# Endpoint projection phase (`project_ends`): attention PSUM tile, its hand-off between PE and ACT, and the stage order and lags

A Trainium2 kernel in raw Bass, reviewed for correctness before it was run.

## The reference

~~~python
import numpy as np
import jax
import jax.numpy as jnp
def _softmax(x, axis=-1):
    return jax.nn.softmax(x, axis=axis)
def _gelu(x):
    return jax.nn.gelu(x, approximate=True)
def _silu(x):
    return jax.nn.silu(x)
def _sigmoid(x):
    return jax.nn.sigmoid(x)
def _layernorm(x, axis=-1, eps=1e-05):
    m = jnp.mean(x, axis=axis, keepdims=True)
    v = jnp.var(x, axis=axis, keepdims=True)
    return (x - m) / jnp.sqrt(v + eps)
def _scatter_add(tgt, idx, src, axis=0):
    return tgt.at[idx].add(src)
def _segment_sum(src, seg, n):
    return jax.ops.segment_sum(src, seg, n)
kernel_name = 'mk_gnn_preln_d4_gnn_r64_2df694'
def setup_inputs(seed: int=0):
    np.random.seed(seed)
    _w = jnp.asarray
    def _rec_inputs():
        import jax
        import jax.numpy as jnp
        _gk = jax.random.key(seed)
        x = -0.000202 + 1 * jax.random.normal(jax.random.fold_in(_gk, 1), (50000, 128), jnp.float32)
        src = jax.random.randint(jax.random.fold_in(_gk, 2), (12500,), 0, 50000, jnp.int32)
        dst = jnp.minimum((50000 * jax.random.uniform(jax.random.fold_in(_gk, 3), (12500,)) ** 2.0).astype(jnp.int32), 49999)
        _o = jnp.argsort(dst, stable=True)
        src = src[_o]
        dst = dst[_o]
        edge_attr_128 = 5.93493e-05 + 1.00006 * jax.random.normal(jax.random.fold_in(_gk, 12), (12500, 128), jnp.float32)
        return (x, src, dst, edge_attr_128)
    x, src, dst, edge_attr_128 = _rec_inputs()
    def _L0_gnn_setup():
        import jax, jax.numpy as jnp
        import numpy as np
        N_NODES = 50000
        N_EDGES = 25000
        IN_DIM = 128
        HEADS = 4
        OUT_DIM = 32
        LEAKY_SLOPE = 0.2
        BETA = 0.5
        C = 1.2
        key = jax.random.key(seed)
        k1, k2, k3, k4, k5, k6 = jax.random.split(key, 6)
        x = jax.random.normal(k1, (N_NODES, IN_DIM), dtype=jnp.float32)
        edge_index = jax.random.randint(k2, (2, N_EDGES), 0, N_NODES, dtype=jnp.int64)
        glorot = 1.0 / np.sqrt(IN_DIM)
        W = jax.random.uniform(k3, (IN_DIM, HEADS * OUT_DIM), jnp.float32, -glorot, glorot)
        att_src = jax.random.uniform(k4, (HEADS, OUT_DIM), jnp.float32, -glorot, glorot)
        att_dst = jax.random.uniform(k5, (HEADS, OUT_DIM), jnp.float32, -glorot, glorot)
        bias = jnp.zeros((HEADS * OUT_DIM,), jnp.float32)
        return {'x': x, 'edge_index': edge_index, 'W': W, 'att_src': att_src, 'att_dst': att_dst, 'bias': bias}
    _L0_gnn_all = _L0_gnn_setup()
    _L0_gnn_in = {k: v for k, v in _L0_gnn_all.items() if k in ('W', 'att_src', 'att_dst', 'bias')}
    del _L0_gnn_all
    def _L1_gnn_setup():
        import jax, jax.numpy as jnp
        import numpy as np
        N_NODES = 50000
        N_EDGES = 9375
        HIDDEN = 128
        N_GRAPHS = 32
        key = jax.random.key(seed)
        ks = jax.random.split(key, 8)
        x = jax.random.normal(ks[0], (N_NODES, HIDDEN), dtype=jnp.float32)
        edge_index = jax.random.randint(ks[1], (2, N_EDGES), 0, N_NODES, dtype=jnp.int64)
        edge_attr = jax.random.normal(ks[2], (N_EDGES, HIDDEN), dtype=jnp.float32)
        u = jax.random.normal(ks[3], (N_GRAPHS, HIDDEN), dtype=jnp.float32)
        batch = jax.random.randint(ks[4], (N_NODES,), 0, N_GRAPHS, dtype=jnp.int64)
        s1 = 1.0 / np.sqrt(2 * HIDDEN)
        s2 = 1.0 / np.sqrt(HIDDEN)
        W1 = jax.random.uniform(ks[5], (2 * HIDDEN, HIDDEN), jnp.float32, -s1, s1)
        b1 = jnp.zeros((HIDDEN,), jnp.float32)
        W2 = jax.random.uniform(ks[6], (HIDDEN, HIDDEN), jnp.float32, -s2, s2)
        b2 = jnp.zeros((HIDDEN,), jnp.float32)
        return {'x': x, 'edge_index': edge_index, 'edge_attr': edge_attr, 'u': u, 'batch': batch, 'W1': W1, 'b1': b1, 'W2': W2, 'b2': b2}
    _L1_gnn_all = _L1_gnn_setup()
    _L1_gnn_in = {k: v for k, v in _L1_gnn_all.items() if k in ('u', 'W1', 'b1', 'W2', 'b2')}
    del _L1_gnn_all
    def _L2_gnn_setup():
        import jax, jax.numpy as jnp
        import numpy as np
        N_NODES = 100000
        N_EDGES = 25000
        IN_CH = 128
        OUT_CH = 128
        key = jax.random.key(seed)
        k1, k2, k3, k4 = jax.random.split(key, 4)
        x = jax.random.normal(k1, (N_NODES, IN_CH), dtype=jnp.float32)
        edge_index = jax.random.randint(k2, (2, N_EDGES), 0, N_NODES, dtype=jnp.int64)
        bound = 1.0 / np.sqrt(IN_CH)
        W = jax.random.uniform(k3, (OUT_CH, IN_CH), minval=-bound, maxval=bound, dtype=jnp.float32)
        b = jax.random.uniform(k4, (OUT_CH,), minval=-bound, maxval=bound, dtype=jnp.float32)
        return {'x': x, 'edge_index': edge_index, 'W': W, 'b': b}
    _L2_gnn_all = _L2_gnn_setup()
    _L2_gnn_in = {k: v for k, v in _L2_gnn_all.items() if k in ('W', 'b')}
    del _L2_gnn_all
    def _L3_gnn_setup():
        import jax, jax.numpy as jnp
        import numpy as np
        N = 50000
        E = 12500
        IN_DIM = 128
        HID = 64
        HEADS = 4
        OUT_DIM = 128
        def _gat_conv(x, src, dst, W, a_src, a_dst, bias, heads, out_ch):
            n = x.shape[0]
            h = (x @ W).reshape(n, heads, out_ch)
            alpha_s = jnp.einsum('nhc,hc->nh', h, a_src)
            alpha_d = jnp.einsum('nhc,hc->nh', h, a_dst)
            e = jax.nn.leaky_relu(alpha_s[src] + alpha_d[dst], 0.2)
            m = jax.ops.segment_max(e, dst, num_segments=n)
            m = jnp.where(jnp.isfinite(m), m, 0.0)
            ex = jnp.exp(e - m[dst])
            denom = jax.ops.segment_sum(ex, dst, num_segments=n)
            alpha = ex / denom[dst]
            out = jax.ops.segment_sum(alpha[:, :, None] * h[src], dst, num_segments=n)
            return out.reshape(n, heads * out_ch) + bias
        key = jax.random.key(seed)
        ks = jax.random.split(key, 12)
        s = lambda fan: 1.0 / np.sqrt(fan)
        return {'features': jax.random.normal(ks[0], (N, IN_DIM), jnp.float32), 'edge_index': jax.random.randint(ks[1], (2, E), 0, N, jnp.int64), 'W1': jax.random.normal(ks[2], (IN_DIM, HEADS * HID), jnp.float32) * s(IN_DIM), 'att_src1': jax.random.normal(ks[3], (HEADS, HID), jnp.float32) * s(HID), 'att_dst1': jax.random.normal(ks[4], (HEADS, HID), jnp.float32) * s(HID), 'bias1': jnp.zeros((HEADS * HID,), jnp.float32), 'W2': jax.random.normal(ks[5], (HEADS * HID, OUT_DIM), jnp.float32) * s(HEADS * HID), 'att_src2': jax.random.normal(ks[6], (1, OUT_DIM), jnp.float32) * s(OUT_DIM), 'att_dst2': jax.random.normal(ks[7], (1, OUT_DIM), jnp.float32) * s(OUT_DIM), 'bias2': jnp.zeros((OUT_DIM,), jnp.float32)}
    _L3_gnn_all = _L3_gnn_setup()
    _L3_gnn_in = {k: v for k, v in _L3_gnn_all.items() if k in ('W1', 'att_src1', 'att_dst1', 'bias1', 'W2', 'att_src2', 'att_dst2', 'bias2')}
    del _L3_gnn_all
    return {'x': x, 'src': src, 'dst': dst, 'edge_attr_128': edge_attr_128, 'L0_gnn_W': _L0_gnn_in['W'], 'L0_gnn_att_src': _L0_gnn_in['att_src'], 'L0_gnn_att_dst': _L0_gnn_in['att_dst'], 'L0_gnn_bias': _L0_gnn_in['bias'], 'L1_gnn_u': _L1_gnn_in['u'], 'L1_gnn_W1': _L1_gnn_in['W1'], 'L1_gnn_b1': _L1_gnn_in['b1'], 'L1_gnn_W2': _L1_gnn_in['W2'], 'L1_gnn_b2': _L1_gnn_in['b2'], 'L2_gnn_W': _L2_gnn_in['W'], 'L2_gnn_b': _L2_gnn_in['b'], 'L3_gnn_W1': _L3_gnn_in['W1'], 'L3_gnn_att_src1': _L3_gnn_in['att_src1'], 'L3_gnn_att_dst1': _L3_gnn_in['att_dst1'], 'L3_gnn_bias1': _L3_gnn_in['bias1'], 'L3_gnn_W2': _L3_gnn_in['W2'], 'L3_gnn_att_src2': _L3_gnn_in['att_src2'], 'L3_gnn_att_dst2': _L3_gnn_in['att_dst2'], 'L3_gnn_bias2': _L3_gnn_in['bias2']}
def reference(x, src, dst, edge_attr_128, L0_gnn_W, L0_gnn_att_src, L0_gnn_att_dst, L0_gnn_bias, L1_gnn_u, L1_gnn_W1, L1_gnn_b1, L1_gnn_W2, L1_gnn_b2, L2_gnn_W, L2_gnn_b, L3_gnn_W1, L3_gnn_att_src1, L3_gnn_att_dst1, L3_gnn_bias1, L3_gnn_W2, L3_gnn_att_src2, L3_gnn_att_dst2, L3_gnn_bias2):
    import jax
    import jax.numpy as jnp
    def _L0_gnn_ref(x, edge_index, W, att_src, att_dst, bias):
        import jax, jax.numpy as jnp
        import numpy as np
        N_NODES = 50000
        N_EDGES = 25000
        IN_DIM = 128
        HEADS = 4
        OUT_DIM = 32
        LEAKY_SLOPE = 0.2
        BETA = 0.5
        C = 1.2
        N = x.shape[0]
        H, D = att_src.shape
        loop = jnp.arange(N, dtype=edge_index.dtype)
        src = jnp.concatenate([edge_index[0], loop])
        dst = jnp.concatenate([edge_index[1], loop])
        xp = (x @ W).reshape(N, H, D)
        a_src = jnp.einsum('nhd,hd->nh', xp, att_src)
        a_dst = jnp.einsum('nhd,hd->nh', xp, att_dst)
        alpha = jax.nn.leaky_relu(a_src[src] + a_dst[dst], LEAKY_SLOPE)
        amax = jax.ops.segment_max(alpha, dst, num_segments=N)
        e = jnp.exp(alpha - amax[dst])
        denom = jax.ops.segment_sum(e, dst, num_segments=N)
        w = e / (denom[dst] + 1e-16)
        msg = xp[src] * w[:, :, None]
        out = jax.ops.segment_sum(msg, dst, num_segments=N).reshape(N, H * D)
        z = out + bias
        return BETA * z + (C - BETA) * (z * jax.nn.sigmoid(z))
    def _L1_gnn_ref(x, edge_index, edge_attr, u, batch, W1, b1, W2, b2):
        import jax, jax.numpy as jnp
        import numpy as np
        N_NODES = 50000
        N_EDGES = 9375
        HIDDEN = 128
        N_GRAPHS = 32
        col = edge_index[1]
        agg = jax.ops.segment_sum(edge_attr, col, num_segments=x.shape[0])
        combined = jnp.concatenate([x, agg], axis=1)
        h = jax.nn.relu(combined @ W1 + b1)
        return h @ W2 + b2
    def _L2_gnn_ref(x, edge_index, W, b):
        import jax, jax.numpy as jnp
        import numpy as np
        N_NODES = 100000
        N_EDGES = 25000
        IN_CH = 128
        OUT_CH = 128
        n = x.shape[0]
        src, dst = (edge_index[0], edge_index[1])
        agg = jax.ops.segment_sum(x[src], dst, num_segments=n)
        ones_e = jnp.ones((edge_index.shape[1],), dtype=x.dtype)
        neighbor_count = jax.ops.segment_sum(ones_e, dst, num_segments=n)
        neighbor_count = jnp.maximum(neighbor_count, 1.0)[:, None]
        agg = (x + agg) / (1.0 + neighbor_count)
        out = agg @ W.T + b
        return jax.nn.leaky_relu(out, negative_slope=0.2)
    def _L3_gnn_ref(features, edge_index, W1, att_src1, att_dst1, bias1, W2, att_src2, att_dst2, bias2):
        import jax, jax.numpy as jnp
        import numpy as np
        N = 50000
        E = 12500
        IN_DIM = 128
        HID = 64
        HEADS = 4
        OUT_DIM = 128
        def _gat_conv(x, src, dst, W, a_src, a_dst, bias, heads, out_ch):
            n = x.shape[0]
            h = (x @ W).reshape(n, heads, out_ch)
            alpha_s = jnp.einsum('nhc,hc->nh', h, a_src)
            alpha_d = jnp.einsum('nhc,hc->nh', h, a_dst)
            e = jax.nn.leaky_relu(alpha_s[src] + alpha_d[dst], 0.2)
            m = jax.ops.segment_max(e, dst, num_segments=n)
            m = jnp.where(jnp.isfinite(m), m, 0.0)
            ex = jnp.exp(e - m[dst])
            denom = jax.ops.segment_sum(ex, dst, num_segments=n)
            alpha = ex / denom[dst]
            out = jax.ops.segment_sum(alpha[:, :, None] * h[src], dst, num_segments=n)
            return out.reshape(n, heads * out_ch) + bias
        n = features.shape[0]
        loops = jnp.arange(n, dtype=edge_index.dtype)
        src = jnp.concatenate([edge_index[0], loops])
        dst = jnp.concatenate([edge_index[1], loops])
        act = lambda v: jax.nn.leaky_relu(v, 0.2)
        x = _gat_conv(features, src, dst, W1, att_src1, att_dst1, bias1, HEADS, HID)
        x = act(x)
        x = _gat_conv(x, src, dst, W2, att_src2, att_dst2, bias2, 1, OUT_DIM)
        x = act(x)
        return x + features
    edge_index = jnp.stack([src, dst])
    batch0 = jnp.zeros((50000,), jnp.int32)
    h = jnp.maximum(_layernorm(x, axis=-1), 0.0)
    x = x + _L0_gnn_ref(h, edge_index, L0_gnn_W, L0_gnn_att_src, L0_gnn_att_dst, L0_gnn_bias)
    h = jnp.maximum(_layernorm(x, axis=-1), 0.0)
    x = x + _L1_gnn_ref(h, edge_index, edge_attr_128, L1_gnn_u, batch0, L1_gnn_W1, L1_gnn_b1, L1_gnn_W2, L1_gnn_b2)
    h = jnp.maximum(_layernorm(x, axis=-1), 0.0)
    x = x + _L2_gnn_ref(h, edge_index, L2_gnn_W, L2_gnn_b)
    h = jnp.maximum(_layernorm(x, axis=-1), 0.0)
    x = x + _L3_gnn_ref(h, edge_index, L3_gnn_W1, L3_gnn_att_src1, L3_gnn_att_dst1, L3_gnn_bias1, L3_gnn_W2, L3_gnn_att_src2, L3_gnn_att_dst2, L3_gnn_bias2)
    return x
_drawn_inputs = setup_inputs
def setup_inputs(seed=0):
    import zlib
    import numpy as np
    out = dict(_drawn_inputs(seed))
    spreads = {'L0_gnn_bias': (0.0, 0.1),
     'L1_gnn_b1': (0.0, 0.1),
     'L1_gnn_b2': (0.0, 0.1),
     'L3_gnn_bias1': (0.0, 0.281),
     'L3_gnn_bias2': (0.0, 0.1)}
    factors = {'L0_gnn_att_src': 8.0,
     'L0_gnn_att_dst': 57.467,
     'L3_gnn_att_src1': 22.556,
     'L3_gnn_att_dst1': 64.0,
     'L3_gnn_att_src2': 25.527,
     'L3_gnn_att_dst2': 64.0}
    for name, (base, spread) in spreads.items():
        noise = np.random.default_rng([zlib.crc32(name.encode()), seed]).standard_normal(out[name].shape)
        drawn = base * np.exp(spread * noise) if base else spread * noise
        out[name] = jnp.asarray(drawn.astype(out[name].dtype))
    for name, factor in factors.items():
        out[name] = (out[name] * factor).astype(out[name].dtype)
    return out
~~~

## The kernel before

This version deadlocked:

~~~text
DeadlockException: Deadlock detected!
simulate(): machine quiescent with 41 timeline(s) still parked — deadlock:
  core 0 I-3428: parked on SemWait { wait: SyncWait { sync_type: semaphore, id: 177, ant_name: Some("p0_gathered_dst1"), wait_mode: sem_ge_imm, wait_value: Some(128), wait_reg: None }, receive_overhead_ns: 0 }
  core 0 I-3628: parked on SemWait { wait: SyncWait { sync_type: semaphore, id: 187, ant_name: Some("p0_src_ready"), wait_mode: sem_ge_imm, wait_value: Some(2), wait_reg: None }, receive_overhead_ns: 8 }
  core 0 I-3945: parked on SemWait { wait: SyncWait { sync_type: semaphore, id: 191, ant_name: Some("p0_mm_done"), wait_mode: sem_ge_imm, wait_value: Some(1), wait_reg: None }, receive_overhead_ns: 4 }
  core 0 I-4196: parked on DeviceAcquire { device: Engine { engine: PE, component: WAIT_STAGE }, role: OTHER, parts: DeviceParts { mask: 65535, mode: 0 } }
  core 0 I-4196: parked on SemWait { wait: SyncWait { sync_type: semaphore, id: 190, ant_name: Some("p0_ht_ready"), wait_mode: sem_ge_imm, wait_value: Some(1), wait_reg: None }, receive_overhead_ns: 29 }
  core 0 I-4197: parked on DeviceAcquire { device: Engine { engine: PE, component: WAIT_STAGE }, role: OTHER, parts: DeviceParts { mask: 65535, mode: 0 } }
  core 0 I-4198: parked on DeviceAcquire { device: Engine { engine: PE, component: WAIT_STAGE }, role: OTHER, parts: DeviceParts { mask: 65535, mode: 0 } }
[cut]
~~~

Parts that the change does not touch are left out, as marked.

~~~python
from contextlib import ExitStack
import concourse.bass as bass
from concourse import mybir
F32 = mybir.dt.float32
I32 = mybir.dt.int32
ALU = mybir.AluOpType
ACT = mybir.ActivationFunctionType
AX = mybir.AxisListType.X
P = 128
D = 128
TG = 4
NS = 4
GROUP = P * TG
EPS = 1e-5
SLOPE = 0.2
BIG = 1e30
def past(eng, sem, value):
    if isinstance(value, int) and value <= 0:
        return
    eng.wait_ge(sem, value)
class Chain:
    def __init__(self, eng, sem):
# ... lines 23 to 92 left out
def load_weights(nc, ctx, a):
    w = Net()
    def sb(name, shape, dt=F32):
        return ctx.enter_context(nc.sbuf_tensor(name, shape, dt))
# ... lines 97 to 118 left out
    with ExitStack() as tmp:
        att = [tmp.enter_context(nc.sbuf_tensor(f"att{k}", [P, n], F32))
               for k, n in enumerate((D, D, C3 * P, C3 * P, D, D))]
        prod = tmp.enter_context(nc.sbuf_tensor("prod", [P, 8, C3 * P], F32))
        w2t = tmp.enter_context(nc.psum_tensor("w2t", [P, D], F32))
        loaded = tmp.enter_context(nc.semaphore("weights_loaded"))
        ident_step = tmp.enter_context(nc.semaphore("ident_step"))
        prod_ready = tmp.enter_context(nc.semaphore("prod_ready"))
        w2_turned = tmp.enter_context(nc.semaphore("w2_turned"))
# ... lines 128 to 180 left out
def dense_pass(nc, w, x_dram, tables, out_dram):
    t2_dram, t3_dram, t4_dram = tables
    N = x_dram.shape[0]
# ... lines 184 to 188 left out
    with ExitStack() as ctx:
        def sb(name, shape, dt=F32):
            return [ctx.enter_context(nc.sbuf_tensor(f"d_{name}{s}", shape, dt)) for s in range(NS)]
        def pb(name, shape):
            return [ctx.enter_context(nc.psum_tensor(f"d_{name}{s}", shape, F32)) for s in range(NS)]
        def sem(name):
            return ctx.enter_context(nc.semaphore("d_" + name))
        def banks(pa):
            return pa[:, :, :].rearrange("p t n -> p (t n)").rearrange("p (b t n) -> p b t n", b=2, t=TG)
        X = sb("x", [P, TG, D])
# ... lines 199 to 202 left out
        XH = sb("xh", [P, TG, D])
        OUT = sb("out", [P, TG, D])
        H = sb("h", [P, TG, D])
        HT = sb("ht", [P, TG, P])
# ... lines 207 to 214 left out
        G = sb("g", [P, TG, D + 2])
        Z4 = sb("z4", [P, TG, D])
        L4 = sb("l4", [P, TG, D])
        ST = [sb(f"st{k}", [P, TG, 6]) for k in range(4)]
        MV = [sb(f"mv{k}", [P, TG, 2]) for k in range(4)]
        VE = [sb(f"ve{k}", [P, TG]) for k in range(4)]
        RS = [sb(f"rs{k}", [P, TG]) for k in range(4)]
        NM = [sb(f"nm{k}", [P, TG]) for k in range(4)]
        PA = pb("pa", [P, TG, 2 * D])
        PT = [banks(pa)[:, 0] for pa in PA]
        PB = [banks(pa)[:, 1] for pa in PA]
# ... lines 226 to 271 left out
        def _(pool):
            chain = Chain(pool, pool_step)
            def rstd(k):
                def stage(u, s, r):
                    pool.wait_ge(stats_ready[k], u + 1)
                    layer_rstd(chain, MV[k][s], VE[k][s][:, :], RS[k][s][:, :], w.half[:, :])\
                        .then_inc(rstd_ready[k], 1)
                return stage
            def add_b1(u, s, r):
# ... lines 281 to 300 left out
        def _(act):
            chain = Chain(act, None)
            def turn(k):
                def stage(u, s, r):
                    act.wait_ge(turned[k], u + 1)
                    act.activation(HT[s][:, :, :], PT[s][:, :, :], ACT.Copy).then_inc(ht_ready[k], 1)
                return stage
            def norm(k):
                def stage(u, s, r):
                    act.wait_ge(shift_ready[k], u + 1)
                    if k == 0:
                        past(act, xh_ready, u + 1 - NS)
# ... lines 313 to 329 left out
            def g(u, s, r):
                act.wait_ge(mm4_done, u + 1)
                past(act, g_stored[s], 16 * r)
                past(act, z4_ready, u + 1 - NS)
                act.activation(G[s][:, :, :], PA[s][:, :, 0:D + 2], ACT.Copy).then_inc(g_ready, 1)
            run_slots(act, chain, groups, [
                (turn(1), 1), (c1, 3), (z1, 1), (norm(0), 0), (turn(0), 0), (norm(3), 2), (g, 3), (s0, 0),
                (norm(2), 1), (turn(3), 2), (turn(2), 1), (norm(1), 0)])
        @block.tensor
        def _(pe):
            chain = Chain(pe, None)
            def turn(k):
                def stage(u, s, r):
                    pe.wait_ge(h_ready[k], u + 1)
# ... lines 344 to 348 left out
                return stage
            def mm(k, weight, acc, done):
                def stage(u, s, r):
                    pe.wait_ge(ht_ready[k], u + 1)
                    for j in range(TG):
                        last = pe.matmul(acc[s][:, j, :], HT[s][:, j, :], weight, start=True, stop=True)
                    last.then_inc(done, 1)
                return stage
            def mm1(u, s, r):
                pe.wait_ge(ht_ready[1], u + 1)
                pe.matmul(PB[s][:, :, :], w.w1x[:, :], HT[s][:, :, :], start=True, stop=True).then_inc(mm1_done, 1)
            def mm1b(u, s, r):
                pe.wait_ge(z1_ready, u + 1)
# ... lines 362 to 364 left out
            def mm3(u, s, r):
                pe.wait_ge(ht_ready[3], u + 1)
                pa = PA[s][:, :, :].rearrange("p t n -> p (t n)").rearrange("p (c n) -> p c n", c=C3)
                for c in range(C3):
# ... lines 369 to 383 left out
        def _(dve):
# ... lines 385 to 389 left out
            def stats(k):
                def stage(u, s, r):
                    if k == 0:
                        dve.wait_ge(x_loaded[s], 16 * (r + 1))
                    else:
                        dve.wait_ge(layer_in_ready[k], u + 1)
                    layer_stats(chain, layer_in[k][s], ST[k][s], MV[k][s], TG).then_inc(stats_ready[k], 1)
                return stage
            def shift(k):
                def stage(u, s, r):
                    dve.wait_ge(rstd_ready[k], u + 1)
                    dve.scalar_tensor_tensor(out=NM[k][s][:, :], in0=MV[k][s][:, :, 0], scalar=-1.0,
                                             in1=RS[k][s][:, :], op0=ALU.mult, op1=ALU.mult)\
                        .then_inc(shift_ready[k], 1)
                return stage
            def z0(u, s, r):
# ... lines 406 to 445 left out
class Phase:
# ... lines 447 to 449 left out
    def sb(self, name, shape, dt=F32):
        return self.ctx.enter_context(self.nc.sbuf_tensor(f"{self.name}_{name}", shape, dt))
# ... lines 452 to 455 left out
    def pbs(self, name, shape):
        return [self.ctx.enter_context(self.nc.psum_tensor(f"{self.name}_{name}{s}", shape, F32)) for s in range(self.ns)]
    def stream_sems(self, name):
        return [self.sem(f"{name}{s}") for s in range(self.ns)]
    def pb2(self, name, shape):
        return [self.ctx.enter_context(self.nc.psum_tensor(f"{self.name}_{name}{s}", shape, F32)) for s in range(2)]
    def sem(self, name):
        self.sems.append(self.nc.alloc_semaphore(f"{self.name}_{name}"))
# ... lines 464 to 484 left out
def load_edges(nc, ctx, w, a):
    e = Edges()
    E = a["dst"].shape[0]
    R = max(r for r in range(1, P + 1) if E % r == 0 and (E // r) % TG == 0)
    T = E // R
    assert (T // TG) >= 4
    e.R, e.T, e.units = R, T, T // TG
    def sb(name, shape, dt=F32):
        return ctx.enter_context(nc.sbuf_tensor("e_" + name, shape, dt))
# ... lines 494 to 509 left out
    DX = ph.sb("dx", [R, T + 2], I32)
    DF = ph.sb("df", [R, T + 2])
    CONTN = ph.sb("contn", [R, T])
    TRAIL = ph.sb("trail", [R, T])
    ROWF = ph.sb("rowf", [R, T])
    SAME = ph.sb("same", [R, len(e.shifts), T])
    ONES = ph.sb("ones", [R, T])
    CNT = ph.sb("cnt", [R, T])
    HEADS = ph.sb("heads", [R, R])
    TAILS = ph.sb("tails", [R, R])
    EF = ph.sb("ef", [R, R])
    HB, TB = ph.pb2("pm", [R, R])
    CC = ph.ctx.enter_context(nc.psum_tensor("mask_cc", [R, 1], F32))
# ... lines 523 to 596 left out
def edge_softmax(nc, w, e, name, H, as_src, as_self, ad_self, eps, out, spread):
    R, T = e.R, e.T
    ph = Phase(nc, name)
    A = ph.sb("a", [R, H, T])
    AS = ph.sb("as", [R, H, T])
    L = ph.sb("l", [R, H, T])
    LS = ph.sb("ls", [R, H, T])
    F = ph.sb("f", [R, H, T])
    B = ph.sb("b", [R, H, T])
    FAR = ph.sb("far", [R, 2 * H, T])
    OWN = ph.sb("own", [R, 2 * H, T])
    ENDS = ph.sb("ends", [R, 2, H, R])
    PICK = ph.sb("pick", [R, 2, H, R])
    CM = ph.sb("cm", [R, 2, H])
    DEN = ph.sb("den", [R, H, T])
    DT = ph.sb("dt", [R, H])
    PE_ENDS = [ph.ctx.enter_context(nc.psum_tensor(f"{name}_pe{d}", [R, H, P], F32)) for d in range(2)]
    PE_OWN = [ph.ctx.enter_context(nc.psum_tensor(f"{name}_po{d}", [R, H, P], F32)) for d in range(2)]
    PD = ph.ctx.enter_context(nc.psum_tensor(f"{name}_pd", [R, H], F32))
# ... lines 616 to 724 left out
def gather_rows(pool, chain, table, index, stage, tile, done, u):
# ... lines 726 to 729 left out
    for j in range(TG):
        pool.indirect_dma_start(out=tile[:, j, :], out_offset=None, in_=table,
                                in_offset=bass.IndirectOffsetOnAxis(ap=stage[:, j:j + 1], axis=0)).then_inc(done, 16)
def scatter_rows(pool, chain, table, index, stage, tile, done, u):
    alone(pool)
    n = chain.add(pool.tensor_copy(stage[:, :], index[:, bass.ds(u * TG, TG)]))
    chain.upto(n)
    alone(pool)
    for j in range(TG):
        pool.indirect_dma_start(out=table, out_offset=bass.IndirectOffsetOnAxis(ap=stage[:, j:j + 1], axis=0),
                                in_=tile[:, j, :], in_offset=None, bounds_check=table.shape[0] - 1,
                                oob_is_err=False).then_inc(done, 16)
def project_ends(nc, w, e, name, source_table, keep_dst, weight, main, att, lags):
    R, units = e.R, e.units
    ns = 3
    ph = Phase(nc, name, ns)
    XG, H = (ph.sbs(n, [R, 2, TG, D]) for n in ("xg", "h"))
    IDX = ph.sbs("idx", [R, 2, TG], I32)
    HT = ph.sbs("ht", [P, 2, TG, P])
    ST, MV, VE, RS = (ph.sbs(n, [R, 2 * TG] + d) for n, d in (("st", [6]), ("mv", [2]), ("ve", []), ("rs", [])))
    NM = ph.sbs("nm", [R, TG])
    PT = ph.pbs("pt", [P, 2, TG, P])
    PATT = ph.ctx.enter_context(nc.psum_tensor(f"{name}_patt", [R, ns, len(att), TG, 8], F32))
    gathered_src, gathered_dst = ph.stream_sems("gathered_src"), ph.stream_sems("gathered_dst")
    kept = ph.stream_sems("kept")
    pool_step, dve_step = ph.sem("pool_step"), ph.sem("dve_step")
    stats_ready, rstd_ready, shift_ready, src_ready, dst_ready, turned, ht_ready, mm_done, saved = (
        ph.sem(n) for n in ("stats_ready", "rstd_ready", "shift_ready", "src_ready", "dst_ready", "turned",
                            "ht_ready", "mm_done", "saved"))
    def product(s, side, columns):
        if columns.stop - columns.start == D:
            return PT[s][0:R, side]
        return PT[s][0:R].rearrange("p b t n -> p (b t n)").rearrange("p (t n) -> p t n", t=TG)
    with nc.Block() as block:
        @block.sync
        def _(sp):
            def keep(u, s, r):
                sp.wait_ge(gathered_dst[s], 16 * TG * (r + 1))
                sp.dma_start(tiles(e.x, u), XG[s][:, 1]).then_inc(kept[s], 16)
            def load(u, s, r):
                past(sp, dst_ready, u + 1 - ns)
                sp.dma_start(XG[s][:, 1], tiles(e.x, u)).then_inc(gathered_dst[s], 16)
            run_slots(sp, None, units, [(keep, 1)] if keep_dst else [(load, -1)], ns)
            if keep_dst:
                wait_streams(sp, kept, units, 16)
        @block.gpsimd
        def _(pool):
            chain = Chain(pool, pool_step)
            def gather_src(u, s, r):
                past(pool, src_ready, u + 1 - ns)
                gather_rows(pool, chain, source_table, e.src, IDX[s][:, 0], XG[s][:, 0], gathered_src[s], u)
            def gather_dst(u, s, r):
                past(pool, dst_ready, u + 1 - ns)
                past(pool, kept[s], 16 * r)
                gather_rows(pool, chain, source_table, e.dst, IDX[s][:, 1], XG[s][:, 1], gathered_dst[s], u)
            def rstd(u, s, r):
                pool.wait_ge(stats_ready, u + 1)
                layer_rstd(chain, MV[s], VE[s][:, :], RS[s][:, :], w.half[0:R, :]).then_inc(rstd_ready, 1)
            run_slots(pool, chain, units, [(gather_src, 0)] + ([(gather_dst, 0)] if keep_dst else [])
                      + [(rstd, lags["rstd"])], ns)
        @block.scalar
        def _(act):
            def norm(u, s, r):
                act.wait_ge(shift_ready, u + 1)
                past(act, turned, u + 1 - ns)
                norm_rows(act, H[s][:, 0], XG[s][:, 0], RS[s], NM[s]).then_inc(src_ready, 1)
            def turn(u, s, r):
                act.wait_ge(turned, u + 1)
                for side in (0, 1):
                    last = act.activation(HT[s][:, side, :, 0:R], PT[s][:, side, :, 0:R], ACT.Relu)
                last.then_inc(ht_ready, 1)
            def save(u, s, r):
                act.wait_ge(mm_done, u + 1)
                alone(act)
                for side, columns, out in main:
                    act.activation(out[:, bass.ds(u * TG, TG), :], product(s, side, columns), ACT.Copy)
                for k, (side, columns, out) in enumerate(att):
                    last = act.activation(out[:, bass.ds(u * TG, TG), :],
                                          PATT[:, s, k, :, 0:columns.stop - columns.start], ACT.Copy)
                last.then_inc(saved, 1)
            run_slots(act, None, units, [(save, lags["save"]), (norm, lags["norm"]), (turn, lags["ht"])], ns)
        @block.tensor
        def _(pe):
            def turn(u, s, r):
                pe.wait_ge(src_ready, u + 1)
                pe.wait_ge(dst_ready, u + 1)
                past(pe, saved, u + 1 - ns)
                for side in (0, 1):
                    for j in range(TG):
                        last = pe.transpose(PT[s][:, side, j, 0:R], H[s][:, side, j, :], w.ident[0:R, 0:R])
                last.then_inc(turned, 1)
            def mm(u, s, r):
                pe.wait_ge(ht_ready, u + 1)
                for side, columns, out in main:
                    for j in range(TG):
                        pe.matmul(product(s, side, columns)[:, j, :], HT[s][:, side, j, 0:R], weight[:, columns],
                                  start=True, stop=True)
                for k, (side, columns, out) in enumerate(att):
                    for j in range(TG):
                        last = pe.matmul(PATT[:, s, k, j, 0:columns.stop - columns.start], HT[s][:, side, j, 0:R],
                                         weight[:, columns], start=True, stop=True)
                last.then_inc(mm_done, 1)
            run_slots(pe, None, units, [(mm, lags["mm"]), (turn, lags["norm"])], ns)
        @block.vector
        def _(dve):
            chain = Chain(dve, dve_step)
            def stats(u, s, r):
                dve.wait_ge(gathered_src[s], 16 * TG * (r + 1))
                dve.wait_ge(gathered_dst[s], (16 * TG if keep_dst else 16) * (r + 1))
                alone(dve)
                layer_stats(chain, XG[s][:, :, :, :].rearrange("p b t n -> p (b t) n"), ST[s], MV[s], 2 * TG)\
                    .then_inc(stats_ready, 1)
            def shift(u, s, r):
                dve.wait_ge(rstd_ready, u + 1)
                layer_shift(dve, NM[s], MV[s][:, 0:TG], RS[s][:, 0:TG]).then_inc(shift_ready, 1)
            def norm(u, s, r):
                dve.wait_ge(rstd_ready, u + 1)
                past(dve, turned, u + 1 - ns)
                layer_norm(chain, XG[s][:, 1], MV[s][:, TG:2 * TG], RS[s][:, TG:2 * TG], H[s][:, 1], TG)\
                    .then_inc(dst_ready, 1)
            run_slots(dve, chain, units, [(shift, lags["norm"]), (norm, lags["norm"]), (stats, 1)], ns)
    ph.end()
def per_head(ap, u, d):
    v = ap[:, :, bass.ds(u * TG, TG)].rearrange("p h t -> p t h")
# ... lines 854 to 858 left out
def sum_runs(nc, w, e, name, msg, H, sm, carried):
# ... lines 860 to 862 left out
    M = ph.sb2("m", [R, TG, width])
    RUN = ph.sb2("run", [R, TG, width])
    CS = ph.sb2("cs", [R, TG])
    PC = ph.ctx.enter_context(nc.psum_tensor(f"{name}_pc", [R, width], F32))
    step, run_ready, stored, tail_done = (ph.sem(n) for n in ("dve_step", "run_ready", "stored", "tail_done"))
    last_run = RUN[(units - 1) % 2][:, TG - 1, :]
    with nc.Block() as block:
# ... lines 870 to 893 left out
        def _(act):
            def body(i, streams):
                for s in streams:
                    act.wait_ge(run_ready, 2 * i + s + 1)
                    alone(act)
                    act.activation(tiles(msg, 2 * i + s), RUN[s][:, :, :], ACT.Copy).then_inc(stored, 1)
            run_units(act, None, units, body)
            act.wait_ge(tail_done, 1)
# ... lines 902 to 907 left out
def sum_layer0(nc, w, e, name, xps, xpd, edge_attr, sm, carried0, carried1):
    R, units, H = e.R, e.units, w.H0
    ph = Phase(nc, name)
    M = ph.sb2("m", [R, TG, D])
    RUN = ph.sb2("run", [R, TG, D])
    EA = ph.sb2("ea", [R, TG, D])
    ER = ph.sb2("er", [R, TG, D])
    CS = ph.sb2("cs", [R, TG])
    A = ph.sb2("a", [R, TG, D])
    B = ph.sb2("b", [R, TG, D])
    PC = ph.pb2("pc", [R, D])
# ... lines 919 to 924 left out
    with nc.Block() as block:
        @block.sync
        def _(sp):
            def body(i, streams):
                for s in streams:
                    u = 2 * i + s
                    past(sp, er_ready, u - 1)
                    sp.dma_start(EA[s][:, :, :], ea[:, bass.ds(u * TG, TG), :]).then_inc(ea_loaded[s], 16)
            run_units(sp, None, units, body)
        @block.gpsimd
# ... lines 935 to 948 left out
        def _(act):
            def body(i, streams):
                for s in streams:
# ... lines 952 to 954 left out
                    alone(act)
                    act.activation(tiles(xpd, u), ER[s][:, :, :], ACT.Copy).then_inc(er_stored, 1)
            run_units(act, None, units, body)
            act.wait_ge(tail_done, 1)
# ... lines 959 to 1002 left out
def destination_moves(sp, units, dram, tile_in, loaded, load_after, tile_out=None, ready=None, kept=None, lag=0):
# ... lines 1004 to 1013 left out
    if ready is not None:
        for s in range(NS):
            sp.wait_ge(kept[s], 16 * len(range(s, units, NS)))
def add_carried(dve, chain, out, run, carried, lead, lead_at, u):
    alone(dve)
# ... lines 1019 to 1029 left out
def wait_streams(eng, sems, units, each):
    for s, sem in enumerate(sems):
        eng.wait_ge(sem, each * len(range(s, units, len(sems))))
def layers01(nc, w, e, name, out0, agg1, sm, carried0, carried1, table):
    R, units, H = e.R, e.units, w.H0
# ... lines 1035 to 1037 left out
    HT, AT = (ph.sbs(n, [P, TG, P]) for n in ("ht", "at"))
    IDX, LEAD = ph.sbs("idx", [R, TG], I32), ph.sbs("lead", [R, TG])
    ST, MV, VE, RS, NM = (ph.sbs(n, [R, TG] + d) for n, d in (
        ("st", [6]), ("mv", [2]), ("ve", []), ("rs", []), ("nm", [])))
    PH, PG = (ph.pbs(n, [P, TG, P]) for n in ("ph", "pg"))
# ... lines 1043 to 1049 left out
    with nc.Block() as block:
# ... lines 1051 to 1054 left out
        def _(pool):
            chain = Chain(pool, pool_step)
            def rstd(u, s, r):
                pool.wait_ge(stats_ready, u + 1)
                layer_rstd(chain, MV[s], VE[s][:, :], RS[s][:, :], w.half[0:R, :]).then_inc(rstd_ready, 1)
            def scatter(u, s, r):
                pool.wait_ge(x2_ready, u + 1)
# ... lines 1062 to 1066 left out
        def _(act):
            def s0(u, s, r):
# ... lines 1069 to 1071 left out
                act.activation(X2[s][:, :, :], Z0[s][:, :, :], ACT.Silu).then_inc(s0_ready, 1)
            def norm(u, s, r):
                act.wait_ge(shift_ready, u + 1)
                past(act, turned, u + 1 - NS)
                norm_rows(act, HN[s], X1[s], RS[s], NM[s]).then_inc(h_ready, 1)
            def turn(u, s, r):
                act.wait_ge(turned, u + 1)
                act.activation(HT[s][:, :, 0:R], PH[s][:, :, 0:R], ACT.Copy)
                act.activation(AT[s][:, :, 0:R], PG[s][:, :, 0:R], ACT.Copy).then_inc(ht_ready, 1)
            def z1(u, s, r):
                act.wait_ge(mm1_done, u + 1)
                act.activation(HT[s][:, :, 0:R], PH[s][:, :, 0:R], ACT.Relu, bias=w.b1[:, 0:1]).then_inc(z1_ready, 1)
            run_slots(act, None, units, [(norm, 2), (turn, 2), (s0, 0), (z1, 2)])
        @block.tensor
        def _(pe):
            def turn(u, s, r):
                past(pe, x2_ready, u + 1 - NS)
                pe.wait_ge(ag_ready, u + 1)
# ... lines 1090 to 1095 left out
            def mm1(u, s, r):
                pe.wait_ge(ht_ready, u + 1)
                pe.matmul(PH[s][:, :, 0:R], w.w1x[:, :], HT[s][:, :, 0:R], start=True, stop=False)
                pe.matmul(PH[s][:, :, 0:R], w.w1e[:, :], AT[s][:, :, 0:R], start=False, stop=True)\
# ... lines 1100 to 1108 left out
        def _(dve):
# ... lines 1110 to 1135 left out
            def stats(u, s, r):
                dve.wait_ge(x1_ready, u + 1)
                layer_stats(chain, X1[s], ST[s], MV[s], TG).then_inc(stats_ready, 1)
            def shift(u, s, r):
                dve.wait_ge(rstd_ready, u + 1)
                layer_shift(dve, NM[s], MV[s], RS[s]).then_inc(shift_ready, 1)
            def x2(u, s, r):
                dve.wait_ge(mm1b_done, u + 1)
# ... lines 1144 to 1147 left out
def gather_norm(nc, w, e, name, table, out, carried):
    R, units = e.R, e.units
    ph = Phase(nc, name)
    XG, HN, HR, RUN = (ph.sb2(n, [R, TG, D]) for n in ("xg", "h", "hr", "run"))
    IDX = ph.sb2("idx", [R, TG], I32)
    CS = ph.sb2("cs", [R, TG])
    ST, MV, VE, RS = ph.sb2("st", [R, TG, 6]), ph.sb2("mv", [R, TG, 2]), ph.sb2("ve", [R, TG]), ph.sb2("rs", [R, TG])
    PC = ph.ctx.enter_context(nc.psum_tensor(f"{name}_pc", [R, D], F32))
# ... lines 1156 to 1159 left out
    with nc.Block() as block:
        @block.gpsimd
        def _(pool):
# ... lines 1163 to 1167 left out
            def body(i, streams):
                for s in streams:
                    pool.wait_ge(stats_ready, 2 * i + s + 1)
                    layer_rstd(chain, MV[s], VE[s][:, :], RS[s][:, :], w.half[0:R, :]).then_inc(rstd_ready, 1)
                for s in streams:
                    if not (isinstance(i, int) and 2 * (i + 1) + s >= units):
# ... lines 1174 to 1177 left out
        def _(act):
            def body(i, streams):
# ... lines 1180 to 1183 left out
                for s in streams:
                    act.wait_ge(run_ready, 2 * i + s + 1)
                    alone(act)
                    act.activation(tiles(out, 2 * i + s), RUN[s][:, :, :], ACT.Copy).then_inc(stored, 1)
            run_units(act, None, units, body)
            act.wait_ge(tail_done, 1)
# ... lines 1190 to 1196 left out
        def _(dve):
            chain = Chain(dve, dve_step)
            chain.add(dve.memset(RUN[1][:, TG - 1, :], 0.0))
            def body(i, streams):
                for s in streams:
                    dve.wait_ge(gathered[s], 16 * TG * (i + 1))
                    alone(dve)
                    layer_stats(chain, XG[s], ST[s], MV[s], TG).then_inc(stats_ready, 1)
                for s in streams:
                    u = 2 * i + s
                    dve.wait_ge(rstd_ready, u + 1)
                    past(dve, hr_ready, u - 1)
                    layer_norm(chain, XG[s], MV[s], RS[s], HN[s], TG).then_inc(h_ready, 1)
# ... lines 1210 to 1226 left out
def layer2(nc, w, e, name, run, carried, table):
# ... lines 1228 to 1230 left out
    HT = ph.sbs("ht", [P, TG, P])
    IDX, LEAD = ph.sbs("idx", [R, TG], I32), ph.sbs("lead", [R, TG])
    ST, MV, VE, RS, NM = (ph.sbs(n, [R, TG] + d) for n, d in (
        ("st", [6]), ("mv", [2]), ("ve", []), ("rs", []), ("nm", [])))
    PT, PB = (ph.pbs(n, [P, TG, P]) for n in ("pt", "pb"))
# ... lines 1236 to 1240 left out
    with nc.Block() as block:
# ... lines 1242 to 1245 left out
        def _(pool):
            chain = Chain(pool, pool_step)
            def rstd(u, s, r):
                pool.wait_ge(stats_ready, u + 1)
                layer_rstd(chain, MV[s], VE[s][:, :], RS[s][:, :], w.half[0:R, :]).then_inc(rstd_ready, 1)
            def scatter(u, s, r):
                pool.wait_ge(x3_ready, u + 1)
# ... lines 1253 to 1257 left out
        def _(act):
            def norm(u, s, r):
                act.wait_ge(shift_ready, u + 1)
                past(act, t_ready, u + 1 - NS)
                norm_rows(act, HN[s], X[s], RS[s], NM[s]).then_inc(h_ready, 1)
            def turn(u, s, r):
                act.wait_ge(turned, u + 1)
                act.activation(HT[s][:, :, 0:R], PT[s][:, :, 0:R], ACT.Copy).then_inc(ht_ready, 1)
            def z2(u, s, r):
                act.wait_ge(mm_done, u + 1)
                past(act, scattered[s], 16 * TG * r)
                past(act, kept[s], 16 * r)
                act.activation(X3[s][:, :, :], PB[s][0:R, :, 0:D], ACT.Copy).then_inc(z2_ready, 1)
            run_slots(act, None, units, [(turn, 1), (z2, 2), (norm, 0)])
        @block.tensor
        def _(pe):
            def turn(u, s, r):
                pe.wait_ge(t_ready, u + 1)
                past(pe, ht_ready, u + 1 - NS)
                for j in range(TG):
                    last = pe.transpose(PT[s][:, j, 0:R], T[s][:, j, :], w.ident[0:R, 0:R])
                last.then_inc(turned, 1)
            def mm(u, s, r):
                pe.wait_ge(ht_ready, u + 1)
                past(pe, z2_ready, u + 1 - NS)
                bias_rows(pe, w, R, PB[s][0:R, :, 0:D], w.b2)
                for j in range(TG):
                    last = pe.matmul(PB[s][0:R, j, 0:D], HT[s][:, j, 0:R], w.w2[:, :], start=False, stop=j == TG - 1)
                last.then_inc(mm_done, 1)
            run_slots(pe, None, units, [(turn, 1), (mm, 1)])
        @block.vector
        def _(dve):
            chain = Chain(dve, dve_step)
            def stats(u, s, r):
                dve.wait_ge(loaded[s], 16 * (r + 1))
                layer_stats(chain, X[s], ST[s], MV[s], TG).then_inc(stats_ready, 1)
            def carry(u, s, r):
                past(dve, turned, u + 1 - NS)
                add_carried(dve, chain, T[s], run, carried, e.lead, LEAD[s], u).then_inc(carried_in, 1)
            def shift(u, s, r):
                dve.wait_ge(rstd_ready, u + 1)
                layer_shift(dve, NM[s], MV[s], RS[s]).then_inc(shift_ready, 1)
            def mean(u, s, r):
                dve.wait_ge(h_ready, u + 1)
# ... lines 1302 to 1316 left out
def layer3_first(nc, w, e, name, run, own, sm, carried, table):
# ... lines 1318 to 1320 left out
    X, HN = (ph.sbs(n, [R, TG, D]) for n in ("x", "h"))
    V, SELF = (ph.sbs(n, [R, TG, W3]) for n in ("v", "self"))
    G = ph.sbs("g", [R, TG, D + 2])
    VT = ph.sbs("vt", [P, C3, TG, P])
    HT = [vt[:, 0] for vt in VT]
    IDX, LEAD = ph.sbs("idx", [R, TG], I32), ph.sbs("lead", [R, TG])
    ST, MV, VE, RS, NM = (ph.sbs(n, [R, TG] + d) for n, d in (
        ("st", [6]), ("mv", [2]), ("ve", []), ("rs", []), ("nm", [])))
    PA = ph.pbs("pa", [P, TG, W3])
# ... lines 1330 to 1337 left out
    with nc.Block() as block:
# ... lines 1339 to 1342 left out
        def _(pool):
            chain = Chain(pool, pool_step)
            def rstd(u, s, r):
                pool.wait_ge(stats_ready, u + 1)
                layer_rstd(chain, MV[s], VE[s][:, :], RS[s][:, :], w.half[0:R, :]).then_inc(rstd_ready, 1)
            def xh(u, s, r):
                pool.wait_ge(h_ready, u + 1)
# ... lines 1350 to 1357 left out
        def _(act):
            def norm(u, s, r):
                act.wait_ge(shift_ready, u + 1)
                past(act, turned, u + 1 - NS)
                past(act, xh_ready, u + 1 - NS)
                norm_rows(act, HN[s], X[s], RS[s], NM[s]).then_inc(h_ready, 1)
            def turn(u, s, r):
                act.wait_ge(turned, u + 1)
                act.activation(HT[s][:, :, 0:R], halves(PA[s])[:, 0, :, 0:R], ACT.Copy).then_inc(ht_ready, 1)
            def turn_v(u, s, r):
                act.wait_ge(v_turned, u + 1)
# ... lines 1369 to 1372 left out
            def g(u, s, r):
                act.wait_ge(mm4_done, u + 1)
                past(act, scattered[s], 16 * TG * r)
                act.activation(G[s][:, :, :], PA[s][0:R, :, 0:D + 2], ACT.Copy).then_inc(g_ready, 1)
                act.wait_ge(g_ready, u + 1)
                alone(act)
                act.activation(tiles(own, u), G[s][:, :, :], ACT.Copy).then_inc(g_kept, 1)
            run_slots(act, None, units, [(turn, 1), (turn_v, 3), (g, 4), (norm, 0)])
        @block.tensor
        def _(pe):
            def turn(u, s, r):
                pe.wait_ge(h_ready, u + 1)
                past(pe, g_ready, u + 1 - NS)
# ... lines 1386 to 1388 left out
            def mm3(u, s, r):
                pe.wait_ge(ht_ready, u + 1)
                for j in range(TG):
                    last = pe.matmul(PA[s][0:R, j, :], HT[s][:, j, 0:R], w.w3[:, 0:W3], start=True, stop=True)
                last.then_inc(mm_done, 1)
            def turn_v(u, s, r):
                pe.wait_ge(v_ready, u + 1)
# ... lines 1396 to 1413 left out
        def _(dve):
            chain = Chain(dve, dve_step)
            def stats(u, s, r):
                dve.wait_ge(loaded[s], 16 * (r + 1))
                layer_stats(chain, X[s], ST[s], MV[s], TG).then_inc(stats_ready, 1)
            def shift(u, s, r):
                dve.wait_ge(rstd_ready, u + 1)
                layer_shift(dve, NM[s], MV[s], RS[s]).then_inc(shift_ready, 1)
            def edge_part(u, s, r):
                past(dve, v_turned, u + 1 - NS)
# ... lines 1424 to 1428 left out
            def own_part(u, s, r):
                dve.wait_ge(mm_done, u + 1)
                alone(dve)
                dve.tensor_tensor(heads(SELF[s][:, :, :], H), heads(PA[s][0:R, :, :], H),
# ... lines 1433 to 1439 left out
def gather_last(nc, w, e, name, table, out):
    R, units = e.R, e.units
    ph = Phase(nc, name)
    XG = ph.sb2("xg", [R, TG, D + 2])
    IDX = ph.sb2("idx", [R, TG], I32)
    gathered = ph.sem2("gathered")
    pool_step, stored = ph.sem("pool_step"), ph.sem("stored")
    with nc.Block() as block:
# ... lines 1448 to 1457 left out
        def _(act):
            def body(i, streams):
                for s in streams:
                    act.wait_ge(gathered[s], 16 * TG * (i + 1))
                    alone(act)
                    act.activation(tiles(out, 2 * i + s), XG[s][:, :, :], ACT.Copy).then_inc(stored, 1)
            run_units(act, None, units, body)
    ph.end()
def layer3_second(nc, w, e, name, run, own, sm, carried, out_dram):
    R, units = e.R, e.units
    ph = Phase(nc, name)
    X, V, SELF, Y, OUT = (ph.sbs(n, [R, TG, D]) for n in ("x", "v", "self", "y", "out"))
    IDX, LEAD = ph.sbs("idx", [R, TG], I32), ph.sbs("lead", [R, TG])
# ... lines 1471 to 1517 left out
class Weights:
    def __init__(self, nc, ctx, name, e, H):
        self.w, self.ws, self.rd, self.lrd = (
            ctx.enter_context(nc.sbuf_tensor(f"{name}_{n}", [e.R, H, e.T], F32)) for n in ("w", "ws", "rd", "lrd"))
def sparse_pass(nc, ctx, w, a, tables, out_dram):
    t2, t3, t4 = tables
    e = load_edges(nc, ctx, w, a)
    R, T = e.R, e.T
    e.x = nc.dram_tensor("dst_rows", (R, T, D), F32).ap()
    H0, H3, W3 = w.H0, w.H3, w.C3 * P
    ns = D + H0
    big = ctx.enter_context(nc.sbuf_tensor("big", [R, T, max(ns + D + 2 * H0, W3 + H3, 2 * (D + 2))], F32))
    al = ctx.enter_context(nc.sbuf_tensor("al", [R, T, 2 * H3], F32))
    c0 = ctx.enter_context(nc.sbuf_tensor("c0", [R, D], F32))
    c1 = ctx.enter_context(nc.sbuf_tensor("c1", [R, D], F32))
    c3 = ctx.enter_context(nc.sbuf_tensor("c3", [R, W3], F32))
    sm4 = Weights(nc, ctx, "sm4", e, max(H0, H3))
    sm1 = sm4_as(sm4, 1)
    src0, dst0 = big[:, :, 0:ns], big[:, :, ns:ns + D + 2 * H0]
    project_ends(nc, w, e, "p0", a["x"], True, w.w0,
                 [(0, slice(0, D), src0[:, :, 0:D]), (1, slice(0, D), dst0[:, :, 0:D])],
                 [(0, slice(D, D + H0), src0[:, :, D:D + H0]),
                  (1, slice(D, D + 2 * H0), dst0[:, :, D:D + 2 * H0])],
                 dict(rstd=1, norm=2, ht=3, mm=3, save=3))
    edge_softmax(nc, w, e, "q0", H0, src0[:, :, D:D + H0], dst0[:, :, D:D + H0], dst0[:, :, D + H0:D + 2 * H0],
                 1e-16, sm4, False)
    sum_layer0(nc, w, e, "s0", src0[:, :, 0:D], dst0[:, :, 0:D], a["edge_attr_128"], sm4, c0, c1)
    layers01(nc, w, e, "l01", src0[:, :, 0:D], dst0[:, :, 0:D], sm4, c0, c1, t2)
    gather_norm(nc, w, e, "g2", t2, big[:, :, 0:D], c0)
    layer2(nc, w, e, "l2", big[:, :, 0:D], c0, t3)
    src3 = big[:, :, 0:W3 + H3]
    project_ends(nc, w, e, "p3", t3, False, w.w3,
                 [(0, slice(0, W3), src3[:, :, 0:W3])],
                 [(0, slice(W3, W3 + H3), src3[:, :, W3:W3 + H3]), (1, slice(W3, W3 + 2 * H3), al[:, :, :])],
                 dict(rstd=1, norm=2, ht=3, mm=4, save=5))
    edge_softmax(nc, w, e, "q3", H3, src3[:, :, W3:W3 + H3], al[:, :, 0:H3], al[:, :, H3:2 * H3], 0.0, sm4, True)
    sum_runs(nc, w, e, "s3", src3[:, :, 0:W3], H3, sm4, c3)
    own = big[:, :, 0:D + 2]
    layer3_first(nc, w, e, "l3", src3[:, :, 0:W3], own, sm4, c3, t4)
    src4 = big[:, :, D + 2:2 * (D + 2)]
    gather_last(nc, w, e, "g4", t4, src4)
    edge_softmax(nc, w, e, "q4", 1, src4[:, :, D:D + 1], own[:, :, D:D + 1], own[:, :, D + 1:D + 2], 0.0, sm1, True)
    sum_runs(nc, w, e, "s4", src4[:, :, 0:D], 1, sm1, c0)
    layer3_second(nc, w, e, "l4", src4[:, :, 0:D], own, sm1, c0, out_dram)
class sm4_as:
    def __init__(self, sm, H):
        self.w, self.ws, self.rd, self.lrd = (t[:, 0:H, :] for t in (sm.w, sm.ws, sm.rd, sm.lrd))
def gnn_kernel(nc, a, out):
    N = a["x"].shape[0]
    with ExitStack() as ctx:
        t2 = nc.dram_tensor("t2", (N, D), F32).ap()
        t3 = nc.dram_tensor("t3", (N, D), F32).ap()
        t4 = nc.dram_tensor("t4", (N, D + 2), F32).ap()
# ... lines 1571 to 1573 left out
_INS = ['x', 'src', 'dst', 'edge_attr_128', 'L0_gnn_W', 'L0_gnn_att_src', 'L0_gnn_att_dst', 'L0_gnn_bias',
# ... lines 1575 to 1577 left out
def kernel(**inputs):
# ... lines 1579 to 1584 left out
    for name in _INS:
        a = _np.ascontiguousarray(inputs[name])
        arrays[f"in_{name}_dram"] = a
        args[name] = nc.dram_tensor(f"in_{name}_dram", a.shape, _mybir.dt.from_np(a.dtype), kind="ExternalInput").ap()
    out = nc.dram_tensor("out_0_dram", inputs["x"].shape, _mybir.dt.float32, kind="ExternalOutput").ap()
# ... lines 1590 to 1593 left out
~~~

## The change

The phase gathers the source and destination rows of each edge group, normalises and transposes them, and multiplies them by the layer weights in a three-slot software pipeline across the engines. The change keeps one attention accumulator `PATT` in PSUM, which PE may refill only once ACT has copied it out and raised `att_saved`. ACT copies the attention columns first, so that PE is released early. PE now runs `turn` before `mm`, and the first layer saves one step later, so that each wait is met by work issued in an earlier position.

~~~diff
--- before.py
+++ after.py
@@ -748,15 +748,15 @@
     HT = ph.sbs("ht", [P, 2, TG, P])
     ST, MV, VE, RS = (ph.sbs(n, [R, 2 * TG] + d) for n, d in (("st", [6]), ("mv", [2]), ("ve", []), ("rs", [])))
     NM = ph.sbs("nm", [R, TG])
     PT = ph.pbs("pt", [P, 2, TG, P])
-    PATT = ph.ctx.enter_context(nc.psum_tensor(f"{name}_patt", [R, ns, len(att), TG, 8], F32))
+    PATT = ph.ctx.enter_context(nc.psum_tensor(f"{name}_patt", [R, len(att), TG, 8], F32))
     gathered_src, gathered_dst = ph.stream_sems("gathered_src"), ph.stream_sems("gathered_dst")
     kept = ph.stream_sems("kept")
     pool_step, dve_step = ph.sem("pool_step"), ph.sem("dve_step")
-    stats_ready, rstd_ready, shift_ready, src_ready, dst_ready, turned, ht_ready, mm_done, saved = (
+    stats_ready, rstd_ready, shift_ready, src_ready, dst_ready, turned, ht_ready, mm_done, saved, att_saved = (
         ph.sem(n) for n in ("stats_ready", "rstd_ready", "shift_ready", "src_ready", "dst_ready", "turned",
-                            "ht_ready", "mm_done", "saved"))
+                            "ht_ready", "mm_done", "saved", "att_saved"))
     def product(s, side, columns):
         if columns.stop - columns.start == D:
             return PT[s][0:R, side]
         return PT[s][0:R].rearrange("p b t n -> p (b t n)").rearrange("p (t n) -> p t n", t=TG)
@@ -800,13 +800,14 @@
                 last.then_inc(ht_ready, 1)
             def save(u, s, r):
                 act.wait_ge(mm_done, u + 1)
                 alone(act)
-                for side, columns, out in main:
-                    act.activation(out[:, bass.ds(u * TG, TG), :], product(s, side, columns), ACT.Copy)
                 for k, (side, columns, out) in enumerate(att):
                     last = act.activation(out[:, bass.ds(u * TG, TG), :],
-                                          PATT[:, s, k, :, 0:columns.stop - columns.start], ACT.Copy)
+                                          PATT[:, k, :, 0:columns.stop - columns.start], ACT.Copy)
+                last.then_inc(att_saved, 1)
+                for side, columns, out in main:
+                    last = act.activation(out[:, bass.ds(u * TG, TG), :], product(s, side, columns), ACT.Copy)
                 last.then_inc(saved, 1)
             run_slots(act, None, units, [(save, lags["save"]), (norm, lags["norm"]), (turn, lags["ht"])], ns)
         @block.tensor
         def _(pe):
@@ -823,14 +824,15 @@
                 for side, columns, out in main:
                     for j in range(TG):
                         pe.matmul(product(s, side, columns)[:, j, :], HT[s][:, side, j, 0:R], weight[:, columns],
                                   start=True, stop=True)
+                past(pe, att_saved, u)
                 for k, (side, columns, out) in enumerate(att):
                     for j in range(TG):
-                        last = pe.matmul(PATT[:, s, k, j, 0:columns.stop - columns.start], HT[s][:, side, j, 0:R],
+                        last = pe.matmul(PATT[:, k, j, 0:columns.stop - columns.start], HT[s][:, side, j, 0:R],
                                          weight[:, columns], start=True, stop=True)
                 last.then_inc(mm_done, 1)
-            run_slots(pe, None, units, [(mm, lags["mm"]), (turn, lags["norm"])], ns)
+            run_slots(pe, None, units, [(turn, lags["norm"]), (mm, lags["mm"])], ns)
         @block.vector
         def _(dve):
             chain = Chain(dve, dve_step)
             def stats(u, s, r):
@@ -1537,9 +1539,9 @@
     project_ends(nc, w, e, "p0", a["x"], True, w.w0,
                  [(0, slice(0, D), src0[:, :, 0:D]), (1, slice(0, D), dst0[:, :, 0:D])],
                  [(0, slice(D, D + H0), src0[:, :, D:D + H0]),
                   (1, slice(D, D + 2 * H0), dst0[:, :, D:D + 2 * H0])],
-                 dict(rstd=1, norm=2, ht=3, mm=3, save=3))
+                 dict(rstd=1, norm=2, ht=3, mm=3, save=4))
     edge_softmax(nc, w, e, "q0", H0, src0[:, :, D:D + H0], dst0[:, :, D:D + H0], dst0[:, :, D + H0:D + 2 * H0],
                  1e-16, sm4, False)
     sum_layer0(nc, w, e, "s0", src0[:, :, 0:D], dst0[:, :, 0:D], a["edge_attr_128"], sm4, c0, c1)
     layers01(nc, w, e, "l01", src0[:, :, 0:D], dst0[:, :, 0:D], sm4, c0, c1, t2)
~~~

## The check

The check is the build for the chip, then a run in the instruction-level simulator with its race detector on. The run must end, and the outputs must be finite and agree with the reference within bounds. The ways it can end:

A. it passes
B. a data race: two accesses to the same memory (SBUF, PSUM or DRAM) that nothing orders, a PSUM bank conflict among them
C. a semaphore race: a wait that different increments can meet, or an increment or clear that is not ordered with a wait and can change what the wait sees
D. deadlock or hang: instructions wait on each other for ever, whether the build finds the cycle, the simulator stops, or the run times out
E. NaN or inf turns up in an output or on the way
F. wrong values: finite, but they differ from the reference by more than the check allows
G. a read of memory that was never written or still holds another tile's data, or an access out of bounds
H. the build refuses the kernel: no space, an operand or instruction that the hardware rules do not allow, or a check of the builder such as low-precision accumulation
I. the chip stops the program with an error

## The review, before the run

Sizes: E = 12500 gives R = 125, T = 100 and 25 units. `ns` is 3, so slots do not divide the units evenly, and `run_slots` (not shown) must finish the remainder.

**Deadlock, p0.** The old cycle was in step 3. ACT `save(0)` stood before `turn(0)`, while `mm(0)` needed that `turn(0)`. Taking step i to run unit i−lag:
- ACT now runs `save(i-4), norm(i-2), turn(i-3)`, and PE runs `turn(i-2), mm(i-3)`.
- PE `mm(u)` at step u+3 needs `ht_ready` from ACT `turn(u)` at step u+3. Ahead of that on ACT stand `save(u-1)` and `norm(u+1)`.
- `save(u-1)` needs `mm(u-1)`, at PE step u+2. `norm(u+1)` needs `shift(u+1)` and `turned >= u-1`. Both are met earlier.
- PE `turn(u+1)`, now ahead of `mm(u)`, needs `norm(u+1)` and `saved >= u-1`. `save(u-2)` supplies the latter at ACT step u+2.
- `past(pe, att_saved, u)` needs the attention half of `save(u-1)`, at ACT step u+3. That waits only on `mm(u-1)`.

No cycle remains.

**Deadlock, p3** (mm=4, save=5).
- PE `turn(u)` at step u+2 waits for `saved >= u-2`, that is `save(u-3)`, at ACT step u+2.
- That save needs `mm(u-3)`, at PE step u+1, which needs `turn(u-3)` at ACT step u and the attention copy of `save(u-4)` at ACT step u+1.
- The reuse distance is tight but closes.

**Pool and DVE.** `gather_src(u)` needs `norm(u-3)`, at step u−1. `rstd(u)` at Pool step u+1 needs `stats(u)` at DVE step u+1. That needs the gathers of step u and, ahead of it, `rstd(u-1)` at Pool step u. This is safe.

**PATT.** PE writes it and ACT reads it.
- Before the change, slots shared a bank, so PE could write slot s+1 while ACT read slot s.
- Now `mm(u)` writes after `att_saved >= u`, and `save(u)` reads after `mm_done >= u+1`. Access is strictly alternating.
- `att_saved` is raised once per `save` and is exactly u when the wait passes, because `save(u)` cannot start earlier. For u = 0, `past` returns without a wait.

**PT.** Each slot takes 4 KiB, two banks, so three slots take six banks and PATT a seventh. It fits in eight.
- The order per slot is transpose, `turned`, ACT read, `ht_ready`, matmul, `mm_done`, save, `saved`, next transpose.
- `saved` now rides on the last `main` copy, which is the last read of PT.

**Other reused buffers.**
- `HT[s]`: `turn(u)` on ACT follows PE `turn(u)`, which follows `save(u-3)` and so `mm(u-3)`. Safe.
- `H[s]`: both halves are guarded by `past(..., turned, u + 1 - ns)`. Safe.
- `XG`: the source half is guarded by `src_ready`. The destination half is guarded by `dst_ready` and, in p0, `kept[s] >= 16*r`. Safe.
- `MV, VE, RS, NM, IDX`: new writes trace back through the gathers to both norms of u−3. Safe.

**Semaphores.** Each `gathered` stream gets 64 per trip, or 16 for the p3 load. The next trip cannot start before the previous one is consumed. One more semaphore per phase follows id 192, below 256. The last `att_saved` increment has no waiter, and the same is already true of `saved`.

**Shapes and values.** Attention widths are 4 and 8 within the 8 columns, and every read column is written. The p3 product view is four blocks of 256 columns, none crossing a bank. All matmuls use `start=True, stop=True` on separate columns, so the clearing of a bank's written bits (the Trainium skill, "PSUM — Partial Sum Buffer") loses no sum. The order of copies does not affect values.

**Least trusted.** First is `run_slots` with a lag above `ns`; p3 already built with lag 5, but it had not been run. Second are all phases after p0, which the deadlocked run never reached, so an older race or wrong value could first appear there.

Chances: A 0.66, B 0.11, C 0.04, D 0.06, E 0.02, F 0.06, G 0.02, H 0.02, I 0.01.

Forecast: A.

## The result

The version passed the check.

## Why

Steps are counted as in the review: at step i a stage of lag L runs unit i−L, in listed order. `run_slots` is left out, but the printed parks fit this reading.

**The old cycle.** With `save=3`, ACT's order at step 3 was `save(0)`, `norm(1)`, `turn(0)`. PE's first stage there was `mm(0)`.
- ACT stood at `save(0)`, the waiter on `p0_mm_done` >= 1.
- PE stood at `mm(0)`, the waiter on `p0_ht_ready` >= 1. Its holder is `turn(0)`, which comes later in ACT's code than `save(0)`.
- Neither can move, and both waits are in the tool text.
- The park on `p0_src_ready` >= 2 fits Pool's `gather_src(4)`, since 4 + 1 − 3 = 2. It is owed `norm(1)`, also behind `save(0)`. That park is a consequence.

**Why it closes now.** `dict(rstd=1, norm=2, ht=3, mm=3, save=4)` puts `turn(0)` at step 3 and `save(0)` at step 4. Any save lag of 3 or less leaves `save(u)` ahead of the `turn(u)` that its matmul needs. The earlier run shows this for 3. A lag of 7 would fail the other way: PE `turn(u)` needs `save(u-3)`, which would stand behind ACT `turn(u)`, and that needs PE `turn(u)`. This is counted, not run.

**PATT.** It is one tile now, refilled under `past(pe, att_saved, u)` and read under `act.wait_ge(mm_done, u + 1)`.
- In p0, ACT order covers it as well: `turn(u)` stands behind `save(u-1)` at step u+3, and `mm(u)` waits for `turn(u)`.
- In p3, `turn(u)` is at ACT step u+3 and `save(u-1)` at step u+4, so `ht_ready` does not order the two.
- While p3 has a `turn(u+2)`, PE runs it before `mm(u)`, and its `past(pe, saved, u + 1 - ns)` already asks for `save(u-1)`.
- For `mm(23)` and `mm(24)` of the 25 units no such turn exists. There `att_saved` is the only guard, and leaving it out would let PE write PATT while ACT reads it.
- Writing `u + 1` in that wait would block `mm(0)` on `save(0)`, which waits for `mm(0)`.

**PT.** `saved` rides on the last `main` copy, the final read of the slot, and PE `turn` waits for `saved`. That turn also waits for `src_ready` from a `norm(u)` which stands after `save(u-3)` on ACT, so two things order this reuse.

**Not settled.** No run separates the edits. By the count, the lag alone breaks the cycle; the swap of `turn` and `mm` on PE is not needed for it in either phase (not run). Whether the old PATT, three slots in one bank, would have been reported in p3 is not run, since that version stopped in p0.

## On a chip

The Trainium skill ("PSUM — Partial Sum Buffer") says that two engines on one bank and quadrant at once are not arbitrated: an error is raised and data may be wrong. The PATT and PT hand-offs rest on increments attached to the copies and matmuls themselves, which that page asks for. Nothing shown was run on a chip, so real timing and the accuracy of the gathers and activations there remain open.

## The review in hindsight

The forecast was right. The deciding step was laying ACT's order out by step: "ACT now runs `save(i-4), norm(i-2), turn(i-3)`". It then followed the new `att_saved` wait, and the older `saved` wait of the moved `turn`, on PE back to work at an earlier position. The count for p3, "The reuse distance is tight but closes", was done separately, as the different lags require.

There is one real imprecision, on PATT. The review says "PE could write slot s+1 while ACT read slot s" of the old code, without separating the phases. In p0, ACT's own order put `save(u-1)` before the `turn(u)` that releases `mm(u)`. Only p3, where `save` lies two steps behind `turn`, left the pair open. It also names only `att_saved` as the guard, which is sound but not the whole picture. In p3, PE's `turn`, now listed ahead of `mm`, already waits for the previous save until the last two units. Neither point changes the verdict.

## What to carry to other kernels

In a software pipeline over in-order engines, write out each engine's stage order, with unit numbers, over several steps, and check that no stage stands ahead of another stage on its own engine whose result it needs by way of a second engine. Repeat the count for each set of lags that calls the same code. When PSUM slots are merged or share a bank, find what orders the next write against the last read, and count the draining trips separately, because waits of later units that covered the steady state may be gone there.
